# A change to a kernel

A Trainium2 kernel in raw Bass. Each change is traced through the code before it is run; then its result is given, and at the end why.

## The inputs

From the reference program:

~~~python
kernel_name = 'mk_dlrm_tower_d1_rec_r8_7ae8a9'
~~~

The reference program's inputs, by name, type and shape:

~~~text
dense_ctx: float32 [512, 16]
ids: int32 [512, 26]
tbl_0: float32 [1250, 32]
tbl_1: float32 [1000, 32]
tbl_2: float32 [1000, 32]
tbl_3: float32 [12500, 32]
tbl_4: float32 [12500, 32]
tbl_5: float32 [125000, 32]
tbl_6: float32 [12500, 32]
tbl_7: float32 [125000, 32]
tbl_8: float32 [1250, 32]
tbl_9: float32 [1000, 32]
tbl_10: float32 [1000, 32]
tbl_11: float32 [1000, 32]
tbl_12: float32 [125000, 32]
tbl_13: float32 [125000, 32]
tbl_14: float32 [12500, 32]
tbl_15: float32 [1250, 32]
tbl_16: float32 [1000, 32]
tbl_17: float32 [125000, 32]
tbl_18: float32 [1000, 32]
tbl_19: float32 [1000, 32]
tbl_20: float32 [1000, 32]
tbl_21: float32 [125000, 32]
tbl_22: float32 [12500, 32]
tbl_23: float32 [125000, 32]
tbl_24: float32 [12500, 32]
tbl_25: float32 [12500, 32]
W_top1: float32 [272, 512]
b_top1: float32 [512]
W_top2: float32 [512, 256]
b_top2: float32 [256]
W_top3: float32 [256, 1]
L0_rec_W1: float32 [128, 26, 26]
L0_rec_b1: float32 [128]
L0_rec_W2: float32 [128, 128, 26]
L0_rec_b2: float32 [128]
~~~

## The kernel

This version passes the check below.

~~~python
import concourse.bass as bass
from concourse import mybir
from contextlib import ExitStack
P = 128
BATCH, FIELDS, EMB, HID = 512, 26, 32, 128
DENSE, TOP1, TOP2 = 16, 512, 256
TILES = BATCH // P
QUADS = P // EMB
STEPS = P // QUADS
def tri(m):
    return m * (m + 1) // 2
XF, CUT = 18, 13
ONE = FIELDS
Y_ROW = tri(CUT)
ROWS = (Y_ROW + tri(FIELDS - XF), tri(XF) - tri(CUT) + FIELDS)
LIN = tri(XF) - tri(CUT)
PAIRS = sum(ROWS)
SINGLES = (FIELDS + 1, FIELDS + 1 - CUT)
SLOTS = sum(SINGLES)
W_LIN = FIELDS + FIELDS - CUT
W_ONE = W_LIN + 1
W_MIX = W_ONE + 2
WSLOTS = W_MIX + FIELDS - XF
LO = 13
BAND0 = LO * LO
BANDS = BAND0 + (FIELDS - LO) * FIELDS
FW = BANDS + 1
GROUPS = [(0, 13), (13, 18), (18, 26)]
NG = len(GROUPS)
BANK_STEPS = (4, 8)
TURNS = STEPS // BANK_STEPS[1]
def t_slot(chunk, single):
    return single if chunk == 0 else SINGLES[0] + single - CUT
def w_slot(chunk, single):
    return single if chunk == 0 else FIELDS + single - CUT
def pair_row(m):
    if m >= XF:
        return 0, Y_ROW + tri(m - XF)
    return (0, tri(m)) if m < CUT else (1, tri(m) - tri(CUT))
def band_row(m):
    return m * LO if m < LO else BAND0 + (m - LO) * FIELDS
def program(nc, ids, tables, dense, W1, b1, W2, b2, Wt1, bt1, Wt2, bt2, Wt3, y):
    f32, i32 = mybir.dt.float32, mybir.dt.int32
    ALU, ACT = mybir.AluOpType, mybir.ActivationFunctionType
    ctx = ExitStack()
    with ctx:
        def sb(name, shape, dt=f32):
            return ctx.enter_context(nc.sbuf_tensor(name, shape, dt))
        def ps(name):
            return ctx.enter_context(nc.psum_tensor(name, [P, 512], f32))
        def sem(name):
            return ctx.enter_context(nc.semaphore(name))
        idx = sb("idx", [P, TILES, FIELDS], i32)
        rows = sb("rows", [P, TILES, FIELDS * EMB])
        eT = sb("eT", [P, STEPS, FIELDS])
        e_diag = sb("e_diag", [P, STEPS, FIELDS + 1, QUADS])
        region1 = sb("region1", [P, max(FIELDS * FW, WSLOTS * P + STEPS * PAIRS)])
        F = region1[:, 0:FIELDS * FW].rearrange("p (j n) -> p j n", n=FW)
        WT = region1[:, 0:WSLOTS * P].rearrange("p (s h) -> p s h", h=P)
        pairs = [sb("pairs", [P, STEPS, PAIRS])[:, :, :],
                 region1[:, WSLOTS * P:WSLOTS * P + STEPS * PAIRS].rearrange("p (s r) -> p s r", r=PAIRS)]
        region2 = sb("region2", [P, WSLOTS * P])
        w2 = region2[:, 0:HID * FIELDS].rearrange("p (i j) -> p i j", j=FIELDS)
        wsym = region2[:, :].rearrange("p (s r) -> p s r", r=P)
        region3 = sb("region3", [P, SLOTS * P])
        w2T = region3[:, 0:FIELDS * P].rearrange("p (j h) -> p j h", h=P)
        T = region3[:, :].rearrange("p (s n) -> p s n", n=P)
        w1 = sb("w1", [P, FIELDS, FIELDS])
        S = sb("S", [P, FW])
        ident = sb("ident", [P, P])
        wt1 = sb("wt1", [P, 2, TOP1])
        wt1d = sb("wt1d", [DENSE, TOP1])
        wt2 = sb("wt2", [P, TOP1 // P, TOP2])
        wt3 = sb("wt3", [P, TOP2 // P])
        bias = sb("bias", [P, 8])
        bias_k = sb("bias_k", [P, 2])
        dense_rows = sb("dense_rows", [P, TILES, DENSE])
        denseT = sb("denseT", [DENSE, TILES, STEPS, QUADS])
        z = sb("z", [P, 2, P])
        h1 = sb("h1", [P, TOP1 // P, P])
        h2 = sb("h2", [P, TOP2 // P, P])
        yrow = sb("yrow", [1, TILES, QUADS, STEPS])
        p_t = [[ps("p_t00"), ps("p_t01")], [ps("p_t10"), ps("p_t11")]]
        p_z2, p_h1, p_x, p_w = ps("p_z2"), ps("p_h1"), ps("p_x"), ps("p_w")
        p_w2 = p_t[0]
        p_f = [p_t[1][0], p_t[1][1], p_z2, p_h1]
        p_wt = [p_w, p_x]
        ids_in, w1_in, w2_in, small_in, dense_in, top_in = map(
            sem, ("ids_in", "w1_in", "w2_in", "small_in", "dense_in", "top_in"))
        field_in = [[sem(f"field_in{t}_{g}") for g in range(NG)] for t in range(TILES)]
        ident_zero, ident_ready = sem("ident_zero"), sem("ident_ready")
        diag_zero, static_ready = sem("diag_zero"), sem("static_ready")
        dense_t, dense_saved = sem("dense_t"), sem("dense_saved")
        w2t_done, w2t_saved = sem("w2t_done"), sem("w2t_saved")
        s_sum, s_ready = sem("s_sum"), sem("s_ready")
        f_done, f_saved = sem("f_done"), sem("f_saved")
        wsym_zero, wsym_part, wsym_base, wsym_ready = map(
            sem, ("wsym_zero", "wsym_part", "wsym_base", "wsym_ready"))
        wt_done, wt_saved = sem("wt_done"), sem("wt_saved")
        et_ready, pairs_ready, diag_ready, linear_ready = map(
            sem, ("et_ready", "pairs_ready", "diag_ready", "linear_ready"))
        t_done = [sem("t0_done"), sem("t1_done")]
        t_saved = [sem("t0_saved"), sem("t1_saved")]
        z1_done, z2_done, z_saved = map(sem, ("z1_done", "z2_done", "z_saved"))
        h1_done, h1_saved, h2_done, h2_saved, y_done, y_saved = map(
            sem, ("h1_done", "h1_saved", "h2_done", "h2_saved", "y_done", "y_saved"))
        bias_ready, out_done = sem("bias_ready"), sem("out_done")
        W2T_BANKS = -(-FIELDS // 4)
        WT_BANKS = -(-WSLOTS // 4)
        SMALL = 5
        BANKS = [STEPS // n for n in BANK_STEPS]
        block = ctx.enter_context(nc.Block())
        @block.sync
        def _(sp):
            sp.dma_start(idx[:, :, :], ids.rearrange("(t p) f -> p t f", p=P)).then_inc(ids_in, 16)
            sp.dma_start(region2[:, 0:HID * FIELDS], W2.rearrange("h i j -> h (i j)")).then_inc(w2_in, 16)
            sp.dma_start(wt1[:, :, :], Wt1[0:2 * P, :].rearrange("(c p) n -> p c n", p=P)).then_inc(top_in, 16)
            sp.dma_start(wt1d[:, :], Wt1[2 * P:2 * P + DENSE, :]).then_inc(top_in, 16)
            sp.dma_start(wt2[:, :, :], Wt2.rearrange("(c p) n -> p c n", p=P)).then_inc(top_in, 16)
            sp.dma_start(wt3[:, :], Wt3.rearrange("(c p) o -> p (c o)", p=P),
                         allow_slow_non_contiguous=True).then_inc(top_in, 16)
            sp.wait_ge(y_saved, TILES)
            sp.dma_start(y.rearrange("b o -> o b"), yrow[:, :, :, :].rearrange("o t q s -> o (t q s)")
                         ).then_inc(out_done, 16)
            sp.wait_ge(out_done, 16)
        @block.gpsimd
        def _(pool):
            nc.gpsimd.memset(ident[:, :], 0.0).then_inc(ident_zero, 1)
            pool.wait_ge(ident_zero, 1)
            nc.gpsimd.affine_select(out=ident[:, :], in_=ident[:, :], compare_op=ALU.not_equal, fill=1.0,
                                    base=0, pattern=[[-1, P]], channel_multiplier=1).then_inc(ident_ready, 1)
            pool.wait_ge(ids_in, 16)
            for t in range(TILES):
                for g, (f0, f1) in enumerate(GROUPS):
                    for f in range(f0, f1):
                        pool.indirect_dma_start(
                            rows[:, t, f * EMB:(f + 1) * EMB], None, tables[f],
                            bass.IndirectOffsetOnAxis(ap=idx[:, t, f:f + 1], axis=0),
                        ).then_inc(field_in[t][g], 16)
        @block.scalar
        def _(act):
            act.dma_start(w1[:, :, :], W1).then_inc(w1_in, 16)
            act.dma_start(S[:, BANDS:FW], b1.unsqueeze(1), allow_slow_non_contiguous=True).then_inc(small_in, 16)
            act.dma_start(bias[:, 0:1], b1.unsqueeze(1), allow_slow_non_contiguous=True).then_inc(small_in, 16)
            act.dma_start(bias[:, 1:2], b2.unsqueeze(1), allow_slow_non_contiguous=True).then_inc(small_in, 16)
            act.dma_start(bias[:, 2:6], bt1.rearrange("(c p) -> p c", p=P),
                          allow_slow_non_contiguous=True).then_inc(small_in, 16)
            act.dma_start(bias[:, 6:8], bt2.rearrange("(c p) -> p c", p=P),
                          allow_slow_non_contiguous=True).then_inc(small_in, 16)
            act.dma_start(dense_rows[:, :, :], dense.rearrange("(t p) d -> p t d", p=P)).then_inc(dense_in, 16)
            def singles(t):
                act.wait_ge(et_ready, NG * (t + 1))
                if t == 0:
                    act.wait_ge(static_ready, 1)
                else:
                    act.wait_ge(t_done[1], BANKS[1] * t)
                for q in range(QUADS):
                    part = slice(q * EMB, (q + 1) * EMB)
                    last = nc.scalar.copy(e_diag[part, :, 0:FIELDS, q], eT[part, :, :])
                last.then_inc(diag_ready, 1)
            def linear(t):
                act.wait_ge(et_ready, NG * (t + 1))
                if t == 1:
                    act.wait_ge(wsym_ready, 1)
                if t >= 2:
                    act.wait_ge(t_done[1], BANKS[1] * (t - 1))
                nc.scalar.copy(pairs[t % 2][:, :, ROWS[0] + LIN:PAIRS], eT[:, :, :]).then_inc(linear_ready, 1)
            def save_bank(t, chunk, i):
                n = BANKS[chunk] * t + i
                steps, ns = BANK_STEPS[chunk], SINGLES[chunk]
                col, s0 = i * steps * QUADS, t_slot(chunk, 0 if chunk == 0 else CUT)
                act.wait_ge(t_done[chunk], n + 1)
                nc.scalar.copy(
                    T[0:ROWS[chunk], s0:s0 + ns, col:col + steps * QUADS].rearrange("p s (b q) -> p s b q", q=QUADS),
                    p_t[chunk][i % 2][0:ROWS[chunk], 0:steps * ns * QUADS].rearrange(
                        "p (b s q) -> p s b q", b=steps, q=QUADS),
                ).then_inc(t_saved[chunk], 1)
            def save_turn(t, k):
                save_bank(t, 0, 2 * k)
                save_bank(t, 0, 2 * k + 1)
                save_bank(t, 1, k)
            def save_z(t):
                act.wait_ge(bias_ready, 1)
                if t:
                    act.wait_ge(h1_done, t)
                act.wait_ge(z1_done, t + 1)
                nc.scalar.activation(z[:, 0, :], p_x[:, 0:P], ACT.Identity, bias=bias_k[:, 0:1]).then_inc(z_saved, 1)
                act.wait_ge(z2_done, t + 1)
                nc.scalar.activation(z[:, 1, :], p_z2[:, 0:P], ACT.Identity, bias=bias_k[:, 1:2]).then_inc(z_saved, 1)
            def save_h1(t):
                act.wait_ge(h1_done, t + 1)
                if t:
                    act.wait_ge(h2_done, t)
                for c in range(TOP1 // P):
                    last = nc.scalar.activation(h1[:, c, :], p_h1[:, c * P:(c + 1) * P], ACT.Relu,
                                                bias=bias[:, 2 + c:3 + c])
                last.then_inc(h1_saved, 1)
            def save_h2(t):
                act.wait_ge(h2_done, t + 1)
                if t:
                    act.wait_ge(y_done, t)
                for c in range(TOP2 // P):
                    last = nc.scalar.activation(h2[:, c, :], p_x[:, (1 + c) * P:(2 + c) * P], ACT.Relu,
                                                bias=bias[:, 6 + c:7 + c])
                last.then_inc(h2_saved, 1)
            def save_y(t):
                act.wait_ge(y_done, t + 1)
                nc.scalar.copy(yrow[0:1, t, :, :],
                               p_x[0:1, 3 * P:4 * P].rearrange("o (s q) -> o q s", q=QUADS)).then_inc(y_saved, 1)
            def save_w2t(i):
                n = min(4, FIELDS - 4 * i)
                act.wait_ge(w2t_done, i + 1)
                nc.scalar.copy(w2T[:, 4 * i:4 * i + n, :],
                               p_w2[i % 2][:, 0:n * P].rearrange("p (j h) -> p j h", h=P)).then_inc(w2t_saved, 1)
            save_w2t(0)
            for i in range(W2T_BANKS):
                if i + 1 < W2T_BANKS:
                    save_w2t(i + 1)
                for j in range(4 * i, min(4 * i + 4, FIELDS)):
                    act.wait_ge(f_done, j + 1)
                    nc.scalar.copy(F[:, j, :], p_f[j % 4][:, 0:FW]).then_inc(f_saved, 1)
            act.wait_ge(dense_t, 1)
            nc.scalar.copy(denseT[:, :, :, :],
                           p_x[0:DENSE, :].rearrange("d (t q s) -> d t s q", t=TILES, q=QUADS)).then_inc(dense_saved, 1)
            singles(0)
            linear(0)
            act.wait_ge(wsym_zero, 1)
            act.wait_ge(f_saved, FIELDS)
            for m in range(FIELDS):
                (chunk, r), a0 = pair_row(m), XF if m >= XF else 0
                nc.scalar.copy(wsym[:, w_slot(chunk, m), r:r + m + 1 - a0], F[:, m, band_row(m) + a0:band_row(m) + m + 1])
            nc.scalar.copy(wsym[:, W_LIN, LIN:LIN + FIELDS], F[:, :, BANDS]).then_inc(wsym_base, 1)
            for k in range(TURNS):
                save_turn(0, k)
            for m in range(FIELDS):
                (chunk, r), a0 = pair_row(m), XF if m >= XF else 0
                nc.scalar.copy(wsym[:, W_ONE + chunk, r:r + m + 1 - a0], S[:, band_row(m) + a0:band_row(m) + m + 1])
            nc.scalar.copy(wsym[:, W_MIX:WSLOTS, LIN:LIN + XF],
                           S[:, band_row(XF):BANDS].rearrange("p (m l) -> p m l", l=FIELDS)[:, :, 0:XF]
                           ).then_inc(wsym_base, 1)
            act.wait_ge(wsym_ready, 1)
            for i in range(WT_BANKS):
                n = min(4, WSLOTS - 4 * i)
                act.wait_ge(wt_done, i + 1)
                nc.scalar.copy(WT[0:ROWS[0], 4 * i:4 * i + n, :],
                               p_wt[i % 2][0:ROWS[0], 0:n * P].rearrange("p (s h) -> p s h", h=P)).then_inc(wt_saved, 1)
            for t in range(1, TILES):
                singles(t)
                linear(t)
                save_z(t - 1)
                save_turn(t, 0)
                save_h1(t - 1)
                save_turn(t, 1)
                save_h2(t - 1)
                save_turn(t, 2)
                save_y(t - 1)
                save_turn(t, 3)
            save_z(TILES - 1)
            save_h1(TILES - 1)
            save_h2(TILES - 1)
            save_y(TILES - 1)
        @block.vector
        def _(dve):
            dve.wait_ge(w1_in, 16)
            nc.vector.tensor_tensor(
                S[:, 0:BAND0].rearrange("p (m l) -> p m l", l=LO), w1[:, 0:LO, 0:LO],
                w1[:, 0:LO, 0:LO].rearrange("p l m -> p m l"), ALU.add)
            nc.vector.tensor_tensor(
                S[:, BAND0:BANDS].rearrange("p (m l) -> p m l", l=FIELDS), w1[:, LO:FIELDS, :],
                w1[:, :, LO:FIELDS].rearrange("p l m -> p m l"), ALU.add).then_inc(s_sum, 1)
            dve.wait_ge(s_sum, 1)
            w1f = w1[:, :, :].rearrange("p l m -> p (l m)")
            nc.vector.tensor_copy(S[:, 0:BAND0:LO + 1], w1f[:, 0:LO * FIELDS:FIELDS + 1])
            nc.vector.tensor_copy(S[:, BAND0 + LO:BANDS:FIELDS + 1],
                                  w1f[:, LO * (FIELDS + 1)::FIELDS + 1]).then_inc(s_ready, 1)
            nc.vector.memset(e_diag[:, :, :, :], 0.0).then_inc(diag_zero, 1)
            dve.wait_ge(diag_zero, 1)
            for q in range(QUADS):
                last = nc.vector.memset(e_diag[q * EMB:(q + 1) * EMB, :, ONE, q], 1.0)
            last.then_inc(static_ready, 1)
            dve.wait_ge(small_in, 16 * SMALL)
            nc.vector.tensor_scalar(bias_k[:, :], bias[:, 0:2], float(EMB), None, ALU.mult).then_inc(bias_ready, 1)
            def group(t, g):
                f0, f1 = GROUPS[g]
                dve.wait_ge(field_in[t][g], 16 * (f1 - f0))
                if t and g == 0:
                    dve.wait_ge(linear_ready, t)
                    dve.wait_ge(pairs_ready, NG * t)
                nc.vector.transpose(eT[:, :, f0:f1].rearrange("p b f -> p f b"),
                                    rows[:, t, f0 * EMB:f1 * EMB].rearrange("p (f k) -> p f k", k=EMB)
                                    ).then_inc(et_ready, 1)
                dve.wait_ge(et_ready, NG * t + g + 1)
                if t == 1 and g == 0:
                    dve.wait_ge(wsym_ready, 1)
                if t >= 2 and g == 0:
                    dve.wait_ge(t_done[1], BANKS[1] * (t - 1))
                for m in range(f0, f1):
                    (chunk, r), a0 = pair_row(m), XF if m >= XF else 0
                    r += chunk * ROWS[0]
                    last = nc.vector.tensor_tensor(
                        pairs[t % 2][:, :, r:r + m + 1 - a0], eT[:, :, a0:m + 1],
                        eT[:, :, m:m + 1].to_broadcast([P, STEPS, m + 1 - a0]), ALU.mult)
                last.then_inc(pairs_ready, 1)
            def block_rows(block_, m0, m1):
                if m1 <= LO:
                    return block_[:, m0 * LO:m1 * LO].rearrange("p (m l) -> p m l", l=LO)
                return block_[:, band_row(m0):band_row(m0) + (m1 - m0) * FIELDS].rearrange("p (m l) -> p m l", l=FIELDS)
            def column(m0, m1, a0, a1, b):
                w = LO if m1 <= LO else FIELDS
                part = F[:, a0:a1, band_row(m0):band_row(m0) + (m1 - m0) * w]
                return part.rearrange("p a (m l) -> p m a l", l=w)[:, :, :, b]
            def bands(c0):
                return [(a, b) for a, b in ((c0, LO), (max(c0, LO), FIELDS)) if a < b]
            def weights(b):
                (chunk, r), a0 = pair_row(b), XF if b >= XF else 0
                return a0, lambda c0, c1, a1: wsym[:, w_slot(chunk, c0):w_slot(chunk, c1 - 1) + 1, r:r + a1 - a0]
            def symmetrize():
                dve.wait_ge(wsym_zero, 1)
                dve.wait_ge(f_saved, FIELDS)
                for b in range(FIELDS - 1):
                    a0, dst = weights(b)
                    src = band_row(b)
                    for c0, c1 in bands(b + 1):
                        nc.vector.tensor_tensor(dst(c0, c1, b + 1), F[:, c0:c1, src + a0:src + b + 1],
                                                block_rows(F[:, b, :], c0, c1)[:, :, a0:b + 1], ALU.add)
                for c in range(XF, FIELDS):
                    r = pair_row(c)[1]
                    src = band_row(c)
                    last = nc.vector.tensor_tensor(
                        wsym[:, 0:XF, r:r + c + 1 - XF], F[:, 0:XF, src + XF:src + c + 1],
                        F[:, XF:c + 1, src:src + XF].rearrange("p b a -> p a b"), ALU.add)
                last.then_inc(wsym_part, 1)
                dve.wait_ge(wsym_part, 1)
                dve.wait_ge(wsym_base, 1)
                for b in range(1, FIELDS):
                    a0, dst = weights(b)
                    if b > a0:
                        for c0, c1 in bands(b):
                            nc.vector.tensor_tensor(dst(c0, c1, b), dst(c0, c1, b), column(c0, c1, a0, b, b), ALU.add)
                for c in range(XF + 1, FIELDS):
                    r = pair_row(c)[1]
                    dst = wsym[:, 0:XF, r:r + c - XF]
                    last = nc.vector.tensor_tensor(
                        dst, dst, block_rows(F[:, c, :], XF, c)[:, :, 0:XF].rearrange("p b a -> p a b"), ALU.add)
                last.then_inc(wsym_ready, 1)
            group(0, 0)
            dve.wait_ge(w2t_done, W2T_BANKS)
            nc.vector.memset(region2[:, :], 0.0).then_inc(wsym_zero, 1)
            group(0, 1)
            group(0, 2)
            symmetrize()
            for t in range(1, TILES):
                for g in range(NG):
                    group(t, g)
        @block.tensor
        def _(pe):
            def w2_transposes(i):
                if i >= 2:
                    pe.wait_ge(w2t_saved, i - 1)
                for j in range(4 * i, min(4 * i + 4, FIELDS)):
                    last = nc.tensor.transpose(p_w2[i % 2][:, (j % 4) * P:(j % 4 + 1) * P], w2[:, :, j], ident[:, :])
                last.then_inc(w2t_done, 1)
            pe.wait_ge(ident_ready, 1)
            pe.wait_ge(w2_in, 16)
            w2_transposes(0)
            pe.wait_ge(s_ready, 1)
            pe.wait_ge(small_in, 16 * SMALL)
            for i in range(W2T_BANKS):
                if i + 1 < W2T_BANKS:
                    w2_transposes(i + 1)
                pe.wait_ge(w2t_saved, i + 1)
                for j in range(4 * i, min(4 * i + 4, FIELDS)):
                    if j >= 4:
                        pe.wait_ge(f_saved, j - 3)
                    nc.tensor.matmul(p_f[j % 4][:, 0:FW], w2T[:, j, :], S[:, :], start=True, stop=True).then_inc(f_done, 1)
            pe.wait_ge(dense_in, 16)
            for t in range(TILES):
                last = nc.tensor.matmul(p_x[0:DENSE, t * P:(t + 1) * P], dense_rows[:, t, :], ident[:, :],
                                        start=True, stop=True)
            last.then_inc(dense_t, 1)
            def products(t, chunk, i):
                n = BANKS[chunk] * t + i
                if n >= 2:
                    pe.wait_ge(t_saved[chunk], n - 1)
                w, steps = SINGLES[chunk] * QUADS, BANK_STEPS[chunk]
                r0, s0 = chunk * ROWS[0], chunk * CUT
                for b in range(steps):
                    s = i * steps + b
                    last = nc.tensor.matmul(
                        p_t[chunk][i % 2][0:ROWS[chunk], b * w:(b + 1) * w], pairs[t % 2][:, s, r0:r0 + ROWS[chunk]],
                        e_diag[:, s, s0:FIELDS + 1, :].rearrange("p j q -> p (j q)"), start=True, stop=True)
                last.then_inc(t_done[chunk], 1)
            def turn(t, k):
                if k == 0:
                    pe.wait_ge(pairs_ready, NG * (t + 1))
                    pe.wait_ge(diag_ready, t + 1)
                    pe.wait_ge(linear_ready, t + 1)
                    if t == 0:
                        pe.wait_ge(f_saved, FIELDS)
                products(t, 0, 2 * k)
                products(t, 0, 2 * k + 1)
                products(t, 1, k)
            def weighted(out, terms):
                for n, (w, s, chunk) in enumerate(terms):
                    last = nc.tensor.matmul(out, WT[0:ROWS[chunk], w, :], T[0:ROWS[chunk], s, :],
                                            start=(n == 0), stop=(n == len(terms) - 1))
                return last
            def z_sums(t):
                for chunk in (0, 1):
                    pe.wait_ge(t_saved[chunk], BANKS[chunk] * (t + 1))
                if t:
                    pe.wait_ge(y_saved, t)
                    pe.wait_ge(z_saved, 2 * t)
                weighted(p_x[:, 0:P],
                         [(W_ONE, t_slot(0, ONE), 0), (W_ONE + 1, t_slot(1, ONE), 1)]
                         + [(W_MIX + c - XF, t_slot(1, c), 1) for c in range(XF, FIELDS)]).then_inc(z1_done, 1)
                weighted(p_z2[:, 0:P],
                         [(w_slot(0, c), t_slot(0, c), 0) for c in range(FIELDS)]
                         + [(w_slot(1, c), t_slot(1, c), 1) for c in range(CUT, FIELDS)]
                         + [(W_LIN, t_slot(1, ONE), 1)]).then_inc(z2_done, 1)
            def h1_sums(t):
                if t == 0:
                    pe.wait_ge(top_in, 16 * 4)
                    pe.wait_ge(dense_saved, 1)
                if t:
                    pe.wait_ge(h1_saved, t)
                terms = [(wt1d[:, :], denseT[:, t, :, :].rearrange("d s q -> d (s q)")),
                         (wt1[:, 0, :], z[:, 0, :]), (wt1[:, 1, :], z[:, 1, :])]
                for n, (w, x) in enumerate(terms):
                    if n:
                        pe.wait_ge(z_saved, 2 * t + n)
                    for c in range(TOP1 // P):
                        last = nc.tensor.matmul(p_h1[:, c * P:(c + 1) * P], w[:, c * P:(c + 1) * P], x,
                                                start=(n == 0 and c == 0), stop=(n == 2), skip_group_check=True)
                last.then_inc(h1_done, 1)
            def h2_sums(t):
                pe.wait_ge(h1_saved, t + 1)
                for c in range(TOP2 // P):
                    for k in range(TOP1 // P):
                        last = nc.tensor.matmul(p_x[:, (1 + c) * P:(2 + c) * P], wt2[:, k, c * P:(c + 1) * P], h1[:, k, :],
                                                start=(k == 0), stop=(k == TOP1 // P - 1))
                last.then_inc(h2_done, 1)
            def y_sums(t):
                pe.wait_ge(h2_saved, t + 1)
                for k in range(TOP2 // P):
                    last = nc.tensor.matmul(p_x[0:1, 3 * P:4 * P], wt3[:, k:k + 1], h2[:, k, :],
                                            start=(k == 0), stop=(k == TOP2 // P - 1))
                last.then_inc(y_done, 1)
            for k in range(TURNS):
                turn(0, k)
            pe.wait_ge(wsym_ready, 1)
            pe.wait_ge(wsym_base, 2)
            pe.wait_ge(dense_saved, 1)
            for i in range(WT_BANKS):
                if i >= 2:
                    pe.wait_ge(wt_saved, i - 1)
                for s in range(4 * i, min(4 * i + 4, WSLOTS)):
                    last = nc.tensor.transpose(p_wt[i % 2][0:ROWS[0], (s % 4) * P:(s % 4 + 1) * P],
                                               wsym[:, s, 0:ROWS[0]], ident[:, :])
                last.then_inc(wt_done, 1)
            pe.wait_ge(wt_saved, WT_BANKS)
            z_sums(0)
            for t in range(1, TILES):
                turn(t, 0)
                h1_sums(t - 1)
                turn(t, 1)
                h2_sums(t - 1)
                turn(t, 2)
                y_sums(t - 1)
                turn(t, 3)
                z_sums(t)
            h1_sums(TILES - 1)
            h2_sums(TILES - 1)
            y_sums(TILES - 1)
def kernel(**inputs):
    import numpy as np
    import concourse.bacc as bacc
    from concourse.bass_utils import run_bass_kernel_spmd
    nc = bacc.Bacc("TRN2", target_bir_lowering=False, num_devices=1)
    arrays = {}
    def dram(name):
        a = np.ascontiguousarray(inputs[name])
        arrays[f"in_{name}"] = a
        return nc.dram_tensor(f"in_{name}", a.shape, mybir.dt.from_np(a.dtype), kind="ExternalInput").ap()
    y = nc.dram_tensor("out_y", (BATCH, 1), mybir.dt.float32, kind="ExternalOutput").ap()
    program(nc, dram("ids"), [dram(f"tbl_{f}") for f in range(FIELDS)], dram("dense_ctx"),
            dram("L0_rec_W1"), dram("L0_rec_b1"), dram("L0_rec_W2"), dram("L0_rec_b2"),
            dram("W_top1"), dram("b_top1"), dram("W_top2"), dram("b_top2"), dram("W_top3"), y)
    result = run_bass_kernel_spmd(nc, [arrays], core_ids=[0])
    return result.results[0]["out_y"]
~~~

## The check

Each version is built for the chip and then run in the instruction-level simulator with its race detector on. The run must end, and the outputs must be finite and agree with the reference within bounds. A version can fail by a data race, a semaphore race, a deadlock, NaN or inf, wrong values, a read of memory that it has not written, or a refusal by the build. The simulator fills memory that was never written with NaN and refuses most reads of bytes that still belong to an earlier tile.

## Change 1, to the kernel above

~~~diff
--- before.py
+++ after.py
@@ -82,11 +82,11 @@
         yrow = sb("yrow", [1, TILES, QUADS, STEPS])
         p_t = [[ps("p_t00"), ps("p_t01")], [ps("p_t10"), ps("p_t11")]]
         p_z2, p_h1, p_x, p_w = ps("p_z2"), ps("p_h1"), ps("p_x"), ps("p_w")
-        p_w2 = p_t[0]
+        p_w2 = [p_t[0][0], p_t[0][1], p_w, p_x]
         p_f = [p_t[1][0], p_t[1][1], p_z2, p_h1]
         p_wt = [p_w, p_x]
-        ids_in, w1_in, w2_in, small_in, dense_in, top_in = map(
-            sem, ("ids_in", "w1_in", "w2_in", "small_in", "dense_in", "top_in"))
+        ids_in, w1_in, w2_in, b1_in, small_in, dense_in, top_in = map(
+            sem, ("ids_in", "w1_in", "w2_in", "b1_in", "small_in", "dense_in", "top_in"))
         field_in = [[sem(f"field_in{t}_{g}") for g in range(NG)] for t in range(TILES)]
         ident_zero, ident_ready = sem("ident_zero"), sem("ident_ready")
         diag_zero, static_ready = sem("diag_zero"), sem("static_ready")
@@ -96,19 +96,26 @@
         f_done, f_saved = sem("f_done"), sem("f_saved")
         wsym_zero, wsym_part, wsym_base, wsym_ready = map(
             sem, ("wsym_zero", "wsym_part", "wsym_base", "wsym_ready"))
-        wt_done, wt_saved = sem("wt_done"), sem("wt_saved")
-        et_ready, pairs_ready, diag_ready, linear_ready = map(
-            sem, ("et_ready", "pairs_ready", "diag_ready", "linear_ready"))
+        wt_done = sem("wt_done")
+        wt_saved = [sem("wt_saved_act"), sem("wt_saved_dve")]
+        et_ready, pairs_ready, diag_ready = map(sem, ("et_ready", "pairs_ready", "diag_ready"))
         t_done = [sem("t0_done"), sem("t1_done")]
         t_saved = [sem("t0_saved"), sem("t1_saved")]
         z1_done, z2_done, z_saved = map(sem, ("z1_done", "z2_done", "z_saved"))
         h1_done, h1_saved, h2_done, h2_saved, y_done, y_saved = map(
             sem, ("h1_done", "h1_saved", "h2_done", "h2_saved", "y_done", "y_saved"))
+        h1_saved_dve, h2_saved_dve = sem("h1_saved_dve"), sem("h2_saved_dve")
         bias_ready, out_done = sem("bias_ready"), sem("out_done")
         W2T_BANKS = -(-FIELDS // 4)
         WT_BANKS = -(-WSLOTS // 4)
-        SMALL = 5
+        SMALL = 4
+        LAST = TILES - 1
         BANKS = [STEPS // n for n in BANK_STEPS]
+        def h1_sum(c):
+            bank = (p_h1, p_w)[c // 2]
+            return bank[:, c % 2 * P:(c % 2 + 1) * P]
+        def h2_sum(c):
+            return p_x[:, P:2 * P] if c == 0 else p_w[:, 3 * P:4 * P]
         block = ctx.enter_context(nc.Block())
         @block.sync
         def _(sp):
@@ -139,8 +146,8 @@
                         ).then_inc(field_in[t][g], 16)
         @block.scalar
         def _(act):
+            act.dma_start(S[:, BANDS:FW], b1.unsqueeze(1), allow_slow_non_contiguous=True).then_inc(b1_in, 16)
             act.dma_start(w1[:, :, :], W1).then_inc(w1_in, 16)
-            act.dma_start(S[:, BANDS:FW], b1.unsqueeze(1), allow_slow_non_contiguous=True).then_inc(small_in, 16)
             act.dma_start(bias[:, 0:1], b1.unsqueeze(1), allow_slow_non_contiguous=True).then_inc(small_in, 16)
             act.dma_start(bias[:, 1:2], b2.unsqueeze(1), allow_slow_non_contiguous=True).then_inc(small_in, 16)
             act.dma_start(bias[:, 2:6], bt1.rearrange("(c p) -> p c", p=P),
@@ -148,23 +155,6 @@
             act.dma_start(bias[:, 6:8], bt2.rearrange("(c p) -> p c", p=P),
                           allow_slow_non_contiguous=True).then_inc(small_in, 16)
             act.dma_start(dense_rows[:, :, :], dense.rearrange("(t p) d -> p t d", p=P)).then_inc(dense_in, 16)
-            def singles(t):
-                act.wait_ge(et_ready, NG * (t + 1))
-                if t == 0:
-                    act.wait_ge(static_ready, 1)
-                else:
-                    act.wait_ge(t_done[1], BANKS[1] * t)
-                for q in range(QUADS):
-                    part = slice(q * EMB, (q + 1) * EMB)
-                    last = nc.scalar.copy(e_diag[part, :, 0:FIELDS, q], eT[part, :, :])
-                last.then_inc(diag_ready, 1)
-            def linear(t):
-                act.wait_ge(et_ready, NG * (t + 1))
-                if t == 1:
-                    act.wait_ge(wsym_ready, 1)
-                if t >= 2:
-                    act.wait_ge(t_done[1], BANKS[1] * (t - 1))
-                nc.scalar.copy(pairs[t % 2][:, :, ROWS[0] + LIN:PAIRS], eT[:, :, :]).then_inc(linear_ready, 1)
             def save_bank(t, chunk, i):
                 n = BANKS[chunk] * t + i
                 steps, ns = BANK_STEPS[chunk], SINGLES[chunk]
@@ -191,17 +181,15 @@
                 act.wait_ge(h1_done, t + 1)
                 if t:
                     act.wait_ge(h2_done, t)
-                for c in range(TOP1 // P):
-                    last = nc.scalar.activation(h1[:, c, :], p_h1[:, c * P:(c + 1) * P], ACT.Relu,
-                                                bias=bias[:, 2 + c:3 + c])
+                for c in range(TOP1 // P // (2 if t == LAST else 1)):
+                    last = nc.scalar.activation(h1[:, c, :], h1_sum(c), ACT.Relu, bias=bias[:, 2 + c:3 + c])
                 last.then_inc(h1_saved, 1)
             def save_h2(t):
                 act.wait_ge(h2_done, t + 1)
                 if t:
                     act.wait_ge(y_done, t)
-                for c in range(TOP2 // P):
-                    last = nc.scalar.activation(h2[:, c, :], p_x[:, (1 + c) * P:(2 + c) * P], ACT.Relu,
-                                                bias=bias[:, 6 + c:7 + c])
+                for c in range(TOP2 // P // (2 if t == LAST else 1)):
+                    last = nc.scalar.activation(h2[:, c, :], h2_sum(c), ACT.Relu, bias=bias[:, 6 + c:7 + c])
                 last.then_inc(h2_saved, 1)
             def save_y(t):
                 act.wait_ge(y_done, t + 1)
@@ -211,42 +199,50 @@
                 n = min(4, FIELDS - 4 * i)
                 act.wait_ge(w2t_done, i + 1)
                 nc.scalar.copy(w2T[:, 4 * i:4 * i + n, :],
-                               p_w2[i % 2][:, 0:n * P].rearrange("p (j h) -> p j h", h=P)).then_inc(w2t_saved, 1)
-            save_w2t(0)
+                               p_w2[i % 4][:, 0:n * P].rearrange("p (j h) -> p j h", h=P)).then_inc(w2t_saved, 1)
             for i in range(W2T_BANKS):
-                if i + 1 < W2T_BANKS:
-                    save_w2t(i + 1)
-                for j in range(4 * i, min(4 * i + 4, FIELDS)):
-                    act.wait_ge(f_done, j + 1)
-                    nc.scalar.copy(F[:, j, :], p_f[j % 4][:, 0:FW]).then_inc(f_saved, 1)
+                save_w2t(i)
+            def base_weight(m):
+                (chunk, r), a0 = pair_row(m), XF if m >= XF else 0
+                return nc.scalar.copy(wsym[:, w_slot(chunk, m), r:r + m + 1 - a0],
+                                      F[:, m, band_row(m) + a0:band_row(m) + m + 1])
+            def z1_weight(m):
+                (chunk, r), a0 = pair_row(m), XF if m >= XF else 0
+                return nc.scalar.copy(wsym[:, W_ONE + chunk, r:r + m + 1 - a0],
+                                      S[:, band_row(m) + a0:band_row(m) + m + 1])
+            START = 12
+            weights_left = list(range(FIELDS))
+            for j in range(FIELDS):
+                act.wait_ge(f_done, j + 1)
+                nc.scalar.copy(F[:, j, :], p_f[j % 4][:, 0:FW]).then_inc(f_saved, 1)
+                if j == START:
+                    act.wait_ge(wsym_zero, 1)
+                if j >= START:
+                    act.wait_ge(f_saved, j)
+                    for m in [m for m in weights_left if m < j][:3]:
+                        weights_left.remove(m)
+                        base_weight(m)
+                        z1_weight(m)
+            act.wait_ge(f_saved, FIELDS)
+            for m in weights_left:
+                base_weight(m)
+                z1_weight(m)
+            nc.scalar.copy(wsym[:, W_LIN, LIN:LIN + FIELDS], F[:, :, BANDS])
+            nc.scalar.copy(wsym[:, W_MIX:WSLOTS, LIN:LIN + XF],
+                           S[:, band_row(XF):BANDS].rearrange("p (m l) -> p m l", l=FIELDS)[:, :, 0:XF]
+                           ).then_inc(wsym_base, 1)
             act.wait_ge(dense_t, 1)
             nc.scalar.copy(denseT[:, :, :, :],
                            p_x[0:DENSE, :].rearrange("d (t q s) -> d t s q", t=TILES, q=QUADS)).then_inc(dense_saved, 1)
-            singles(0)
-            linear(0)
-            act.wait_ge(wsym_zero, 1)
-            act.wait_ge(f_saved, FIELDS)
-            for m in range(FIELDS):
-                (chunk, r), a0 = pair_row(m), XF if m >= XF else 0
-                nc.scalar.copy(wsym[:, w_slot(chunk, m), r:r + m + 1 - a0], F[:, m, band_row(m) + a0:band_row(m) + m + 1])
-            nc.scalar.copy(wsym[:, W_LIN, LIN:LIN + FIELDS], F[:, :, BANDS]).then_inc(wsym_base, 1)
             for k in range(TURNS):
                 save_turn(0, k)
-            for m in range(FIELDS):
-                (chunk, r), a0 = pair_row(m), XF if m >= XF else 0
-                nc.scalar.copy(wsym[:, W_ONE + chunk, r:r + m + 1 - a0], S[:, band_row(m) + a0:band_row(m) + m + 1])
-            nc.scalar.copy(wsym[:, W_MIX:WSLOTS, LIN:LIN + XF],
-                           S[:, band_row(XF):BANDS].rearrange("p (m l) -> p m l", l=FIELDS)[:, :, 0:XF]
-                           ).then_inc(wsym_base, 1)
             act.wait_ge(wsym_ready, 1)
-            for i in range(WT_BANKS):
+            for i in range(0, WT_BANKS, 2):
                 n = min(4, WSLOTS - 4 * i)
                 act.wait_ge(wt_done, i + 1)
                 nc.scalar.copy(WT[0:ROWS[0], 4 * i:4 * i + n, :],
-                               p_wt[i % 2][0:ROWS[0], 0:n * P].rearrange("p (s h) -> p s h", h=P)).then_inc(wt_saved, 1)
+                               p_wt[0][0:ROWS[0], 0:n * P].rearrange("p (s h) -> p s h", h=P)).then_inc(wt_saved[0], 1)
             for t in range(1, TILES):
-                singles(t)
-                linear(t)
                 save_z(t - 1)
                 save_turn(t, 0)
                 save_h1(t - 1)
@@ -284,8 +280,7 @@
                 f0, f1 = GROUPS[g]
                 dve.wait_ge(field_in[t][g], 16 * (f1 - f0))
                 if t and g == 0:
-                    dve.wait_ge(linear_ready, t)
-                    dve.wait_ge(pairs_ready, NG * t)
+                    dve.wait_ge(diag_ready, t)
                 nc.vector.transpose(eT[:, :, f0:f1].rearrange("p b f -> p f b"),
                                     rows[:, t, f0 * EMB:f1 * EMB].rearrange("p (f k) -> p f k", k=EMB)
                                     ).then_inc(et_ready, 1)
@@ -301,6 +296,14 @@
                         pairs[t % 2][:, :, r:r + m + 1 - a0], eT[:, :, a0:m + 1],
                         eT[:, :, m:m + 1].to_broadcast([P, STEPS, m + 1 - a0]), ALU.mult)
                 last.then_inc(pairs_ready, 1)
+            def singles(t):
+                if t:
+                    dve.wait_ge(t_done[1], BANKS[1] * t)
+                nc.vector.tensor_copy(pairs[t % 2][:, :, ROWS[0] + LIN:PAIRS], eT[:, :, :])
+                for q in range(QUADS):
+                    part = slice(q * EMB, (q + 1) * EMB)
+                    last = nc.vector.tensor_copy(e_diag[part, :, 0:FIELDS, q], eT[part, :, :])
+                last.then_inc(diag_ready, 1)
             def block_rows(block_, m0, m1):
                 if m1 <= LO:
                     return block_[:, m0 * LO:m1 * LO].rearrange("p (m l) -> p m l", l=LO)
@@ -343,36 +346,48 @@
                     last = nc.vector.tensor_tensor(
                         dst, dst, block_rows(F[:, c, :], XF, c)[:, :, 0:XF].rearrange("p b a -> p a b"), ALU.add)
                 last.then_inc(wsym_ready, 1)
-            group(0, 0)
             dve.wait_ge(w2t_done, W2T_BANKS)
             nc.vector.memset(region2[:, :], 0.0).then_inc(wsym_zero, 1)
-            group(0, 1)
-            group(0, 2)
+            for g in range(NG):
+                group(0, g)
+            singles(0)
             symmetrize()
+            for i in range(1, WT_BANKS, 2):
+                n = min(4, WSLOTS - 4 * i)
+                dve.wait_ge(wt_done, i + 1)
+                nc.vector.tensor_copy(WT[0:ROWS[0], 4 * i:4 * i + n, :],
+                                      p_wt[1][0:ROWS[0], 0:n * P].rearrange("p (s h) -> p s h", h=P)
+                                      ).then_inc(wt_saved[1], 1)
             for t in range(1, TILES):
                 for g in range(NG):
                     group(t, g)
+                singles(t)
+            dve.wait_ge(h1_done, TILES)
+            dve.wait_ge(h2_done, LAST)
+            for c in (2, 3):
+                last = nc.vector.tensor_scalar(h1[:, c, :], h1_sum(c), bias[:, 2 + c:3 + c], 0.0, ALU.add, ALU.max)
+            last.then_inc(h1_saved_dve, 1)
+            dve.wait_ge(h2_done, TILES)
+            dve.wait_ge(y_done, LAST)
+            nc.vector.tensor_scalar(h2[:, 1, :], h2_sum(1), bias[:, 7:8], 0.0, ALU.add, ALU.max).then_inc(h2_saved_dve, 1)
         @block.tensor
         def _(pe):
-            def w2_transposes(i):
-                if i >= 2:
-                    pe.wait_ge(w2t_saved, i - 1)
-                for j in range(4 * i, min(4 * i + 4, FIELDS)):
-                    last = nc.tensor.transpose(p_w2[i % 2][:, (j % 4) * P:(j % 4 + 1) * P], w2[:, :, j], ident[:, :])
-                last.then_inc(w2t_done, 1)
             pe.wait_ge(ident_ready, 1)
             pe.wait_ge(w2_in, 16)
-            w2_transposes(0)
+            for i in range(W2T_BANKS):
+                if i >= 4:
+                    pe.wait_ge(w2t_saved, i - 3)
+                for j in range(4 * i, min(4 * i + 4, FIELDS)):
+                    last = nc.tensor.transpose(p_w2[i % 4][:, (j % 4) * P:(j % 4 + 1) * P], w2[:, :, j], ident[:, :])
+                last.then_inc(w2t_done, 1)
             pe.wait_ge(s_ready, 1)
-            pe.wait_ge(small_in, 16 * SMALL)
-            for i in range(W2T_BANKS):
-                if i + 1 < W2T_BANKS:
-                    w2_transposes(i + 1)
-                pe.wait_ge(w2t_saved, i + 1)
-                for j in range(4 * i, min(4 * i + 4, FIELDS)):
-                    if j >= 4:
-                        pe.wait_ge(f_saved, j - 3)
-                    nc.tensor.matmul(p_f[j % 4][:, 0:FW], w2T[:, j, :], S[:, :], start=True, stop=True).then_inc(f_done, 1)
+            pe.wait_ge(b1_in, 16)
+            for j in range(FIELDS):
+                if j % 4 == 0:
+                    pe.wait_ge(w2t_saved, j // 4 + 1)
+                if j >= 4:
+                    pe.wait_ge(f_saved, j - 3)
+                nc.tensor.matmul(p_f[j % 4][:, 0:FW], w2T[:, j, :], S[:, :], start=True, stop=True).then_inc(f_done, 1)
             pe.wait_ge(dense_in, 16)
             for t in range(TILES):
                 last = nc.tensor.matmul(p_x[0:DENSE, t * P:(t + 1) * P], dense_rows[:, t, :], ident[:, :],
@@ -394,7 +409,6 @@
                 if k == 0:
                     pe.wait_ge(pairs_ready, NG * (t + 1))
                     pe.wait_ge(diag_ready, t + 1)
-                    pe.wait_ge(linear_ready, t + 1)
                     if t == 0:
                         pe.wait_ge(f_saved, FIELDS)
                 products(t, 0, 2 * k)
@@ -424,24 +438,29 @@
                     pe.wait_ge(dense_saved, 1)
                 if t:
                     pe.wait_ge(h1_saved, t)
+                    pe.wait_ge(h2_saved, t)
                 terms = [(wt1d[:, :], denseT[:, t, :, :].rearrange("d s q -> d (s q)")),
                          (wt1[:, 0, :], z[:, 0, :]), (wt1[:, 1, :], z[:, 1, :])]
                 for n, (w, x) in enumerate(terms):
                     if n:
                         pe.wait_ge(z_saved, 2 * t + n)
                     for c in range(TOP1 // P):
-                        last = nc.tensor.matmul(p_h1[:, c * P:(c + 1) * P], w[:, c * P:(c + 1) * P], x,
-                                                start=(n == 0 and c == 0), stop=(n == 2), skip_group_check=True)
+                        last = nc.tensor.matmul(h1_sum(c), w[:, c * P:(c + 1) * P], x,
+                                                start=(n == 0 and c % 2 == 0), stop=(n == 2), skip_group_check=True)
                 last.then_inc(h1_done, 1)
             def h2_sums(t):
                 pe.wait_ge(h1_saved, t + 1)
+                if t == LAST:
+                    pe.wait_ge(h1_saved_dve, 1)
                 for c in range(TOP2 // P):
                     for k in range(TOP1 // P):
-                        last = nc.tensor.matmul(p_x[:, (1 + c) * P:(2 + c) * P], wt2[:, k, c * P:(c + 1) * P], h1[:, k, :],
+                        last = nc.tensor.matmul(h2_sum(c), wt2[:, k, c * P:(c + 1) * P], h1[:, k, :],
                                                 start=(k == 0), stop=(k == TOP1 // P - 1))
                 last.then_inc(h2_done, 1)
             def y_sums(t):
                 pe.wait_ge(h2_saved, t + 1)
+                if t == LAST:
+                    pe.wait_ge(h2_saved_dve, 1)
                 for k in range(TOP2 // P):
                     last = nc.tensor.matmul(p_x[0:1, 3 * P:4 * P], wt3[:, k:k + 1], h2[:, k, :],
                                             start=(k == 0), stop=(k == TOP2 // P - 1))
@@ -449,16 +468,17 @@
             for k in range(TURNS):
                 turn(0, k)
             pe.wait_ge(wsym_ready, 1)
-            pe.wait_ge(wsym_base, 2)
+            pe.wait_ge(wsym_base, 1)
             pe.wait_ge(dense_saved, 1)
             for i in range(WT_BANKS):
                 if i >= 2:
-                    pe.wait_ge(wt_saved, i - 1)
+                    pe.wait_ge(wt_saved[i % 2], i // 2)
                 for s in range(4 * i, min(4 * i + 4, WSLOTS)):
                     last = nc.tensor.transpose(p_wt[i % 2][0:ROWS[0], (s % 4) * P:(s % 4 + 1) * P],
                                                wsym[:, s, 0:ROWS[0]], ident[:, :])
                 last.then_inc(wt_done, 1)
-            pe.wait_ge(wt_saved, WT_BANKS)
+            pe.wait_ge(wt_saved[0], -(-WT_BANKS // 2))
+            pe.wait_ge(wt_saved[1], WT_BANKS // 2)
             z_sums(0)
             for t in range(1, TILES):
                 turn(t, 0)
~~~

### Trace

1. The hunks in order.
- `p_w2` becomes four banks (`p_t00`, `p_t01`, `p_w`, `p_x`), and `b1_in` is new.
- `wt_saved` splits in two, `linear_ready` goes, and `h1_saved_dve`/`h2_saved_dve` arrive. `SMALL` is 4, `LAST` is 3. `h1_sum` spreads over `p_h1` and `p_w`; `h2_sum` over `p_x[:,128:256]` and `p_w[:,384:512]`.
- ACT: the b1 DMA goes first, `singles`/`linear` are removed, the last tile's h1/h2 saves are halved, the w2T saves come first, weight copies are interleaved with F saves, and only even WT banks are saved.
- DVE: it gains `singles`, the odd WT banks and half of the last h1/h2; `region2` is zeroed before the groups.
- PE: a four-bank transpose loop, a new F loop, and new waits in `h1_sums`, `h2_sums`, `y_sums` and the WT loop.

2. W2 transposes. `W2T_BANKS` is 7. Trips i=0..3 use four fresh banks. Trip 4 waits `w2t_saved >= 1` and reuses bank 0; trip 6 waits 3 and reuses `p_w`, whose trip was i=2. ACT saves i=0..6 straight, each after `w2t_done >= i+1`, so no cycle. Could `p_x` (i=3) be overwritten by the dense transposes unread? The F loop waits `w2t_saved >= 7` at j=24 before them. That closes it.

3. F loop. At j=0 PE waits `w2t_saved` 1, at j=12 it waits 4, at j=24 it waits 7. `f_saved >= j-3` guards `p_f[j % 4]`. The b1 column of S has its own semaphore, filled by one DMA, and PE waits 16. `small_in` now counts four bias DMAs, 64, which DVE waits for. Counts agree.

4. Interleaved weight copies. At j=12 ACT waits `wsym_zero`; DVE issues that memset after `w2t_done >= 7`, before any gather wait, so neither side waits on the other. At j=12 ACT waits `f_saved >= 12`, so F rows 0..11 have landed, and m=0,1,2 are taken. By j=16 fifteen are taken; at j=17 the list filtered by m<17 leaves 15 and 16; from then one row per trip, with m=24 taken at j=25. m=25 follows after `f_saved >= 26`. Every m is written once. `z1_weight` reads S columns below `BANDS`; S came from DVE, ordered by `s_ready` to PE and `f_done` to ACT. The only `wsym_base` increment sits on the final `W_MIX` copy, after all of these on the strict-FIFO ScalarE queue, so `wsym_base >= 1` covers both kinds of weight and `W_LIN`.

5. Does DVE's first symmetrize pass collide with these copies? For slot m ACT writes row block `pair_row(m)`. DVE writes block b into slots c above b, and for c≥18 block c into slots 0..17. These blocks differ from the slot's own m, and `W_ONE`.. start at 40, above 38. Disjoint; the second pass waits `wsym_part` and `wsym_base`.

6. `singles` on DVE. ACT's removed wait on `static_ready` protected PE's read of the `ONE` slot. Who does so now? The memsets of `e_diag[..., ONE, q]` precede `singles(0)` on DVE's own queue, and PE waits `diag_ready`, incremented by the last copy. The Trainium skill describes VectorE as strict FIFO, while warning that read-after-write needs a semaphore. Here the copies do not read the memset bytes; the zero fill was waited through `diag_zero`. For eT, group 2 waits `et_ready >= 3t+3` before the copies read it. The linear columns copy precedes the incrementing copy, so `diag_ready` covers them as well.

7. Reuse over tiles. `group(1,0)` waits `diag_ready >= 1`, after the products and singles that read eT. `singles(1)` waits `t_done[1] >= 4`, the end of turn 0's use of `e_diag`. At t=3 it waits 12. `pairs[0]` at t=2 is held by `t_done[1] >= 4` in the group. PE's turn(t) needs `diag_ready >= t+1`, whose DVE wait needs only turn t-1; ACT saves for turn t-1 wait on no later DVE work. No deadlock.

8. region1 aliases F. `pairs[1]` and odd WT writes by DVE follow its own `wsym_base` wait (ACT's F reads) and `wsym_ready`. ACT's even WT writes follow `wsym_ready`. Turn 0 needs `singles(0)`, issued before `symmetrize`, and ACT's `wsym_base` comes before its turn saves, so the chain runs forward.

9. WT banks. `WSLOTS` is 50, `WT_BANKS` 13: evens 7, odds 6. i=2 waits `wt_saved[0] >= 1`, i=3 `wt_saved[1] >= 1`, i=12 `wt_saved[0] >= 6`. PE finally waits 7 and 6. DVE may read PSUM; ACT stays on `p_w`, DVE on `p_x`. `dense_saved` frees `p_x` earlier.

10. h1 and h2 banks. Is `p_w` safe with two users? `h1_sums` has `start` at c=0 and c=2, once per bank on n=0; c=1 and c=3 find cleared bits and overwrite, which matches the Trainium skill's has_written rule. Then n=1,2 accumulate. For t≥1 it waits `h1_saved >= t` and the new `h2_saved >= t`, so ACT's read of `p_w[:,384:512]` is over. `h2_sums` clears bits in `p_w` only after `h1_saved >= t+1`, when h1's groups have ended and been read. Its `p_x` part follows `z_saved` 2t+2. `z_sums(t)` follows `y_sums(t-1)` and `y_saved >= t`.

11. Last tile. ACT takes h1 c=0,1 from `p_h1`, DVE c=2,3 from `p_w`: different banks. DVE waits `h1_done >= 4` and `h2_done >= 3`, covering old h1 reads; PE waits `h1_saved >= 4` and `h1_saved_dve`. h2 splits as `p_x` and `p_w`, with `h2_done >= 4`, `y_done >= 3`, and PE waits `h2_saved_dve`. The operation is add of a [P,1] fp32 bias, then max with 0.0, which equals Relu; bias was waited via `small_in`. No cycle: DVE has no further work due earlier.

12. Net semaphore growth is three; no buffer grows. The riskiest new access is the shared use of `p_w` by h1 and h2, closed by `pe.wait_ge(h2_saved, t)` and `h1_saved`. Every suspicion met a line, so the forecast is a pass.

Verdict before the run: it passes the check (chance of passing: 88 in 100).

### Result

The version passed the check.

## Why change 1 passed

A near version failed with a data race:

~~~text
PsumBankConflict: PSUM bank conflict (core 0): Activation READ(p_t00) and the earlier PE WRITE(p_t00) both use PSUM bank 0, partitions 0-31, and nothing orders them: the earlier instruction is PE instruction #20 and engine Activation is only synchronized with PE instructions through #12.
Prior Instruction I-1027 :  PE Matmult out=[dt.float32@p_t00_set+384:[[512, 128], [1, 128]]] in=[dt.float32@ident_set:[[128, 128], [1, 128]], dt.float32@region2_set+19:[[6400, 128], [26, 128]]] start_tensor_calc=True stop_tensor_calc=True is_transpose=True tile_size=(128, 128) tile_position=(0, 0)  update:S[w2t_done]++1
[cut]
~~~

From that version to this one:

~~~diff
--- before.py
+++ after.py
@@ -200,5 +200,5 @@
                 act.wait_ge(w2t_done, i + 1)
                 nc.scalar.copy(w2T[:, 4 * i:4 * i + n, :],
-                               p_w2[i % 2][:, 0:n * P].rearrange("p (j h) -> p j h", h=P)).then_inc(w2t_saved, 1)
+                               p_w2[i % 4][:, 0:n * P].rearrange("p (j h) -> p j h", h=P)).then_inc(w2t_saved, 1)
             for i in range(W2T_BANKS):
                 save_w2t(i)
~~~

The easiest place to break is the bank rotation of the W2 transposes. PE now writes `p_w2[i % 4]` and, from trip 4, waits only `w2t_saved >= i - 3`. That wait is enough only if ACT reads the same bank in trip i, and `p_w2[i % 4][:, 0:n * P]` in `save_w2t` does so.

The near version kept `p_w2[i % 2]` in the reader. The message shows PE transpose #20, with `region2_set+19` (j=19, trip 4), writing `p_t00_set+384`, while ACT is synchronized only through #12, three trips of four. ACT is therefore in `save_w2t(2)`, past `w2t_done >= 3`, reading `p_w2[0]`, which is `p_t00`. Trip 4 needs just `w2t_saved >= 1`, so nothing orders the two. With `i % 4`, save 2 reads `p_w`, and trip 4 overwrites `p_t00` only after save 0. Trip 6 returns to `p_w` after `w2t_saved >= 3`.

The rule comes from the message: unordered accesses by two engines to one PSUM bank and quadrant (here bank 0, partitions 0-31) conflict. The Trainium skill's PSUM page agrees for one bank and quadrant. The old kernel could read `i % 2` because its writer used `i % 2` and waited `i - 1`.

The other shared bank, `p_w` for h1 and h2, is held by `pe.wait_ge(h2_saved, t)`, `h1_saved` and, on the last tile, `h1_saved_dve`.

On a chip. No chip run of this version is shown, and a pass in the simulator leaves that open.

The trace in hindsight. Step 4's "neither side waits on the other" is worded too strongly: ACT does wait for DVE's `wsym_zero`, and DVE's memset waits, through PE, on `w2t_saved >= 3`; ACT issues all its W2T saves before the F loop, so there is no cycle. Step 2 decided the bank rotation: it matched the waits with the trips, trip 4 at 1 and trip 6 at 3. It left one link unsaid, that ACT's read also uses `i % 4`; the near version broke exactly there, so the step holds for this version but would have read the same for the failing one. Step 12 named the shared `p_w` as the riskiest access; its closing lines hold, but on the last tile `h1_saved` covers only `p_h1`, so the `h1_saved_dve` of step 11 is needed there too, which steps 10 and 12 leave out; no run shows what happens without these waits (not run). The result settles, for the simulator only, the doubts on the interleaved weight copies in steps 4 and 5 and on `singles` moved to DVE in step 6.

To carry over. When a change widens a PSUM bank rotation and loosens the writer's wait to match, check that the reader's index uses the same modulus, since the looser wait protects only the bank the reader really reads.
